# A change to a kernel

A Trainium2 kernel in raw Bass. Each change is traced through the code before it is run; then its result is given, and at the end why.

## The inputs

From the reference program:

~~~python
kernel_name = 'mk_adaln_ffn_d2_seqx_r8_9b0f8c'
~~~

The reference program's inputs, by name, type and shape:

~~~text
x: float32 [64, 32, 512]
cond_128: float32 [64, 128]
fside_S_0: float32 [32]
L0_cond_W0: float32 [128, 128]
L0_cond_b0: float32 [128]
L0_cond_W1: float32 [128, 128]
L0_cond_b1: float32 [128]
L0_cond_W2: float32 [128, 8]
L0_cond_b2: float32 [8]
L0_cond_weight: float32 [8, 32, 32, 1]
L0_cond_bias_k: float32 [8, 32]
L0_ffn_gate_w: int32 [512, 1792]
L0_ffn_gate_z: int32 [4, 1792]
L0_ffn_gate_s: float32 [4, 1792]
L0_ffn_up_w: int32 [512, 1792]
L0_ffn_up_z: int32 [4, 1792]
L0_ffn_up_s: float32 [4, 1792]
L0_ffn_down_w: int32 [1792, 512]
L0_ffn_down_z: int32 [14, 512]
L0_ffn_down_s: float32 [14, 512]
L1_cond_weight: float32 [32, 8, 9]
L1_cond_c_weight: float32 [32, 128]
L1_ffn_gate: float32 [8, 16]
L1_ffn_kernel: float32 [512, 512]
L1_ffn_bias: float32 [512]
L1_ffn_lora_A: float32 [16, 32, 512]
L1_ffn_lora_B: float32 [16, 512, 32]
L1_ffn_lora_A_shared: float32 [32, 512]
L1_ffn_lora_B_shared: float32 [512, 32]
~~~

## The kernel

This version passes the check below. Parts that the changes do not touch are left out, as marked.

~~~python
from contextlib import ExitStack
import concourse.bass as bass
from concourse import mybir
F32 = mybir.dt.float32
F32R = mybir.dt.float32r
I32 = mybir.dt.int32
ALU = mybir.AluOpType
ACT = mybir.ActivationFunctionType
AX = mybir.AxisListType
P = 128
B, S, H = 64, 32, 512
I = 1792
G = H // P
IT = I // P
TOK = 512
TB = B * S // TOK
BB = TOK // S
UNITS = TB * IT
PH = 4
C = H // P
KX = 8
NL, R = 16, 32
GB = 8
QB = 4
NQ = B // QB
BANKS = 8
LAG = 2
HBUF = LAG + 1
SLOTS = 4
AHEAD = 5
MIX_AT = 8
START = dict(w0=128, w1=128, w2=KX, emb=B, cw=128, b0=1, b1=1, fside=1, b2=KX, conv=3 * 128)
KEEP = dict(ident=128, delta=32, wmix=2 * 32, gate=4 * GB, sgu=IT * 2 * G, sd=C * IT, bias=C, bk=32, sha=PH * R)
def spans(widths):
    at, out = 0, {}
    for name, w in widths.items():
        out[name] = (at, at + w)
        at += w
    return out, at
START_AT, START_W = spans(START)
KEEP_AT, KEEP_W = spans(KEEP)
def ring_order():
    out = []
    def add(engine, *tile):
        out.append((tile, engine))
    def codes(it):
        for kind in range(3):
            add("dve", "zero", it, kind)
    codes(0)
    add("act", "hid", 0)
    codes(1)
    add("act", "hid", 1)
    add("act", "logit")
    add("dve", "ctx")
    codes(2)
    add("dve", "att")
    codes(3)
    add("act", "agg", 0)
    for c in range(G):
        add("dve", "mix", 0, c)
    for it in range(4, AHEAD):
        codes(it)
    for u in range(UNITS + LAG):
        tb, it = divmod(u, IT)
        for g in range(G):
            prep = u + AHEAD < IT
            if u < UNITS:
                add("act" if g == 0 else "dve", "gate", u, g)
                if g == 2 and tb + 1 < TB and MIX_AT < it <= MIX_AT + G:
                    add("dve", "mix", tb + 1, it - MIX_AT - 1)
                if g == 1 and prep:
                    add("dve", "zero", u + AHEAD, 0)
                add("act" if g == 0 else "dve", "up", u, g)
                if g in (1, 2) and prep:
                    add("dve", "zero", u + AHEAD, g)
            if u >= LAG:
                add("act", "down", u - LAG, g)
            if g == 0 and tb + 1 < TB and it == MIX_AT:
                add("act", "agg", tb + 1)
    add("dve", "turn", 0)
    for q in range(NQ + 5):
        if q + 1 < NQ:
            add("dve", "turn", q + 1)
        if q < NQ:
            add("dve", "conv", q)
        if 1 <= q <= NQ:
            add("dve", "back", q - 1)
        if 1 <= q <= 2:
            add("dve", "lora_a", 2 * q - 2)
            add("dve", "lora_a", 2 * q - 1)
            add("dve", "lora_b", q - 1)
        if q >= 4 and q % 4 == 0 and q // 4 <= TB:
            add("dve", "ax", q // 4 - 1)
        if q >= 5 and (q - 5) // 4 < TB:
            add("dve", "lin", (q - 5) // 4, (q - 5) % 4)
    return out
def ffn_block_kernel(nc, start, keep, codes, zeros, x_rows, x_phase, k_raw, lora_a, lora_b, shared_b, out):
    ring = ring_order()
    place = {tile: n for n, (tile, _) in enumerate(ring)}
    turns = {"act": 0, "dve": 0}
    freed_at = []
    for _, engine in ring:
        turns[engine] += 1
        freed_at.append((engine, turns[engine]))
    with ExitStack() as ctx:
        def sb(name, shape, dt=F32):
            return ctx.enter_context(nc.sbuf_tensor(name, shape, dt))
        def sem(name):
            return ctx.enter_context(nc.semaphore(name))
        psum = ctx.enter_context(nc.psum_tensor("psum", [P, BANKS, 512], F32))
        wgu = sb("wgu", [P, IT * 2 * G * P], F32R)
        wd = sb("wd", [P, IT * C * P], F32R)
        mixed = sb("mixed", [P, 2, 2, G * TOK], F32R)
        hid = sb("hid", [P, HBUF, 2, TOK], F32R)
        resid = sb("resid", [P, B, PH, S])
        acc = sb("acc", [P, 2, 2, TOK])
        part = sb("part", [P, 3, TOK])
        blocks = sb("blocks", [P, BB // 4, P])
        load = sb("load", [P, 5120])
        abf = sb("abf", [KX, TOK])
        abr = sb("abr", [64, TOK], F32R)
        convw = sb("convw", [P, 2, 3 * P], F32R)
        kc = sb("kc", [P, KEEP_W])
        onesr = sb("onesr", [64, P], F32R)
        identr = sb("identr", [3 * IT, 3 * IT], F32R)
        ones = sb("ones", [1, B])
        attrep = sb("attrep", [P, 2, B])
        att_t = sb("att_t", [KX, B])
        ctxb = sb("ctxb", [P, B])
        soft = sb("soft", [B, 4 + KX])
        def kept(name, rows=P):
            a, b = KEEP_AT[name]
            return kc[0:rows, a:b]
# ... lines 134 to 139 left out
        acc_f = acc[:, :, :, :].rearrange("p a b t -> p (a b t)")
        def first(name, rows=P):
            a, b = START_AT[name]
            return acc_f[0:rows, a:b]
        att_wide = acc_f[0:B, 1024:1280]
        zeros_i = acc_f[0:3 * IT, 1280:1792].bitcast(I32)
        hid_t = acc_f[:, 1792:1920].rearrange("p (n b) -> p n b", n=2)
        zeros_r = wgu_v[0:3 * IT, IT - 1, 1, :, :].rearrange("p g i -> p (g i)")
        stage = load[:, 0:2048].rearrange("p (s n) -> p s n", s=SLOTS)
        xrow = load[:, 2048:4096].rearrange("p (t h) -> p t h", t=4)
        chooser = load[:, 4096:5120].rearrange("p (k n) -> p k n", k=2)
        k_f = load[:, 0:2048]
        la_f = load[:, 2048:4096].rearrange("p (k n) -> p k n", k=4)
        lb_f = load[:, 0:2048].rearrange("p (k n) -> p k n", k=4)
        shb_f = blocks[64:96, :, :].rearrange("p a b -> p (a b)")
        kr = wgu[:, 0:4096].rearrange("p (h k c m) -> p h k c m", h=2, k=PH, c=C)
        ar = wgu[:, 4096:7168].rearrange("p (h k t r) -> p h k t r", h=2, k=PH, t=TB)
        br = wgu[0:96, 7168:11264].rearrange("p (h t c m) -> p h t c m", h=2, t=TB, c=C)
        cin = wd[:, 0:2 * 2 * QB * 130].rearrange("p (s h b m) -> p s h b m", s=2, h=2, b=QB)
        cout = acc_f[:, 0:1024].rearrange("p (s b m) -> p s b m", s=2, b=QB)
        gsel = acc_f[:, 1024:2048].rearrange("p (k n) -> p k n", k=4)
        lin_in = mixed[:, :, :, :].rearrange("p s h (b k o) -> p s h b k o", b=BB, k=PH)
        axr = hid[0:96, :, :, :]
        staged = part
        start_in, keep_in, zeros_in = sem("start_in"), sem("keep_in"), sem("zeros_in")
        codes_in = [sem(f"codes_in{s}") for s in range(SLOTS)]
        rows_in = sem("rows_in")
        resid_in = [sem(f"resid_in{t}") for t in range(TB)]
# ... lines 168 to 170 left out
        freed = {"act": sem("freed_act"), "dve": sem("freed_dve")}
        memsets = sem("memsets")
        zeros_ready = sem("zeros_ready")
        hid_ready = sem("hid_ready")
        negmax_ready, exp_ready = sem("negmax_ready"), sem("exp_ready")
        dve_chain = sem("dve_chain")
        att_ready = sem("att_ready")
        chooser_ready = sem("chooser_ready")
        ab_hi, ab_lo = sem("ab_hi"), sem("ab_lo")
        conv_hi, conv_lo = sem("conv_hi"), sem("conv_lo")
        mix_hi = sem("mix_hi")
        silu_done, prod_done, hid_hi, hid_lo = sem("silu_done"), sem("prod_done"), sem("hid_hi"), sem("hid_lo")
        added = sem("added")
        k_hi, k_lo = sem("k_hi"), sem("k_lo")
        pads = sem("pads")
        turn_hi, back_hi, la_hi, lb_hi, ax_hi = (sem("turn_hi"), sem("back_hi"), sem("la_hi"),
                                                 sem("lb_hi"), sem("ax_hi"))
        sh_hi, sh_lo = sem("sh_hi"), sem("sh_lo")
        gsel_ready = sem("gsel_ready")
        def bank(*tile):
            return psum[:, place[tile] % BANKS, :]
        def is_filled(eng, *tile):
            eng.wait_ge(filled, place[tile] + 1)
        def is_freed(eng, *tile):
            engine, count = freed_at[place[tile]]
            eng.wait_ge(freed[engine], count)
        def choose(eng, tb):
            if tb:
                is_filled(eng, "agg", tb - 1)
            for k in range(2):
                a = attrep[:, k, tb * BB:(tb + 1) * BB].unsqueeze(2).to_broadcast([P, BB, S])
                d = kept("delta").unsqueeze(1).to_broadcast([P, BB, S])
                eng.tensor_tensor(chooser[:, k, :].rearrange("p (b i) -> p b i", b=BB), a, d, ALU.mult)
            if tb:
                eng.wait_ge(ab_lo, tb)
            a = att_t[:, tb * BB:(tb + 1) * BB].unsqueeze(2).to_broadcast([KX, BB, S])
            b = kept("bk", KX).unsqueeze(1).to_broadcast([KX, BB, S])
            eng.tensor_tensor(abf[:, :].rearrange("k (b o) -> k b o", b=BB), a, b, ALU.mult)\
               .then_inc(chooser_ready, 1)
        block = ctx.enter_context(nc.Block())
        @block.sync
        def _(sp):
            def load_codes(it):
                for n in range(3 * it, 3 * it + 3):
                    if n >= SLOTS:
                        is_freed(sp, "zero", *divmod(n - SLOTS, 3))
                    sp.dma_start(stage[:, n % SLOTS, :].bitcast(I32), codes[n]).then_inc(codes_in[n % SLOTS], 16)
            def load_rows(tb):
                if tb:
                    sp.wait_ge(filled, place[("mix", tb - 1, G - 1)] + 1)
                sp.dma_start(xrow, x_rows[tb]).then_inc(rows_in, 16)
            sp.dma_start(zeros_i, zeros).then_inc(zeros_in, 16)
            load_codes(0)
            load_rows(0)
            load_codes(1)
            sp.dma_start(resid[:, 0:BB, :, :], x_phase[:, 0:BB]).then_inc(resid_in[0], 16)
            for it in range(2, IT):
                load_codes(it)
                if it == 3:
                    load_rows(1)
            for tb in range(1, TB):
                sp.dma_start(resid[:, tb * BB:(tb + 1) * BB, :, :],
                             x_phase[:, tb * BB:(tb + 1) * BB]).then_inc(resid_in[tb], 16)
            for tb in range(2, TB):
                load_rows(tb)
            sp.wait_ge(filled, place[("mix", TB - 1, G - 1)] + 1)
            is_freed(sp, "agg", TB - 1)
            sp.dma_start(k_f, k_raw).then_inc(k_in, 16)
            sp.dma_start(la_f, lora_a).then_inc(la_in, 16)
            sp.dma_start(shb_f, shared_b).then_inc(shb_in, 16)
            sp.wait_ge(k_lo, 1)
            sp.dma_start(lb_f, lora_b).then_inc(lb_in, 16)
            for n in range(TB * C):
                tb, c = divmod(n, C)
                is_freed(sp, "lin", tb, c)
                sp.dma_start(out[tb, c], staged[:, n % 3, :]).then_inc(stored[n % 3], 16)
            for s in range(3):
                sp.wait_ge(stored[s], 16 * len(range(s, TB * C, 3)))
        @block.tensor
        def _(pe):
            def claim(*tile):
                n = place[tile]
                if n >= BANKS:
                    engine, count = freed_at[n - BANKS]
                    pe.wait_ge(freed[engine], count)
                return psum[:, n % BANKS, :]
            def spread_zeros(it, kind):
                t = claim("zero", it, kind)
                r = kind * IT + it
                pe.matmul(t, identr[:, r:r + 1].to_broadcast([3 * IT, P]), zeros_r,
                          start=True, stop=True).then_inc(filled, 1)
            def aggregate(tb):
                t = claim("agg", tb)
                pe.wait_ge(chooser_ready, tb + 1)
                for n in range(4):
                    for k in range(2):
                        last = pe.matmul(t[:, n * S:(n + 1) * S], chooser[:, k, n * P:(n + 1) * P],
                                         kept("wmix").rearrange("p (k o) -> p k o", k=2)[:, k, :],
                                         start=(k == 0), stop=(k == 1))
                last.then_inc(filled, 1)
            def mix(tb, c):
                t = claim("mix", tb, c)
                if c == 0:
                    pe.wait_ge(rows_in, 16 * (tb + 1))
                    pe.wait_ge(ab_lo, tb + 1)
                    is_freed(pe, "agg", tb)
                pe.matmul(t, onesr[:, :], abr[:, :], start=True, stop=False)
                for n in range(4):
                    last = pe.matmul(t[:, n * P:(n + 1) * P], xrow[:, n, c * P:(c + 1) * P],
# ... lines 280 to 303 left out
            def turn(q):
                t = claim("turn", q)
                tb = q * QB // BB
                pe.wait_ge(added, (tb + 1) * IT * C)
                for j in range(QB):
                    last = pe.transpose(t[:, j * P:(j + 1) * P],
                                        resid[:, q * QB + j, :, :].rearrange("p k o -> p (k o)"), ident)
                last.then_inc(filled, 1)
# ... lines 312 to 323 left out
            def turn_back(q):
                t = claim("back", q)
                is_freed(pe, "conv", q)
                for j in range(QB):
                    last = pe.transpose(t[:, j * P:(j + 1) * P], cout[:, q % 2, j, :], ident)
                last.then_inc(filled, 1)
# ... lines 330 to 338 left out
            def gate_b(half):
                t = claim("lora_b", half)
                if half == 0:
                    pe.wait_ge(lb_in, 16)
                for n in range(4):
                    last = pe.matmul(t, gsel[:, n, half * P:(half + 1) * P], lb_f[:, n, :],
                                     start=(n == 0), stop=(n == 3))
                last.then_inc(filled, 1)
            THREE = ((0, 0), (0, 1), (1, 0))
# ... lines 348 to 360 left out
            def linear(tb, c):
                t = claim("lin", tb, c)
                if tb == 0 and c == 0:
                    pe.wait_ge(k_lo, 1)
                    is_freed(pe, "lora_b", 1)
                    pe.wait_ge(sh_lo, 2)
                n = 0
                for k in range(PH):
                    for w, x in THREE:
                        pe.matmul(t, kr[:, w, k, c, :], lin_in[:, tb % 2, x, :, k, :],
                                  start=(n == 0), stop=False)
                        n += 1
                if c == 0:
                    is_freed(pe, "ax", tb)
                for n, (w, x) in enumerate(THREE):
                    last = pe.matmul(t, br[:, w, tb, c, :], axr[:, tb % 2, x, :], start=False, stop=(n == 2))
                last.then_inc(filled, 1)
            pe.wait_ge(zeros_ready, 1)
            for (kind, *at), _ in ring:
                if kind == "hid" and at[0] == 0:
                    pe.wait_ge(start_in, 16)
                    pe.matmul(claim("hid", 0)[:, 0:B], first("w0"), first("emb"),
                              start=True, stop=True).then_inc(filled, 1)
                elif kind == "hid":
                    pe.wait_ge(hid_ready, 1)
                    pe.matmul(claim("hid", 1)[:, 0:B], first("w1"), hid_t[:, 0, :],
                              start=True, stop=True).then_inc(filled, 1)
                elif kind == "logit":
                    t = claim("logit")[0:B, 0:KX]
                    pe.wait_ge(hid_ready, 2)
                    pe.wait_ge(memsets, 4)
                    pe.matmul(t, hid_t[:, 1, :], first("w2"), start=True, stop=False)
                    pe.matmul(t, ones[:, :], first("b2", 1), start=False, stop=True).then_inc(filled, 1)
                elif kind == "ctx":
                    pe.matmul(claim("ctx")[:, 0:B], first("cw"), first("emb"),
# ... lines 396 to 429 left out
                    linear(*at)
        @block.scalar
        def _(act):
            act.dma_start(acc_f[:, 0:START_W], start).then_inc(start_in, 16)
            act.dma_start(kc[:, :], keep).then_inc(keep_in, 16)
            act.wait_ge(start_in, 16)
            for n, b in enumerate(("b0", "b1")):
                is_filled(act, "hid", n)
                act.activation(hid_t[:, n, :], bank("hid", n)[:, 0:B], ACT.Gelu, bias=first(b))\
                   .then_inc(freed["act"], 1)
                act.wait_ge(freed["act"], n + 1)
                act.sem_inc(hid_ready, 1)
            act.wait_ge(negmax_ready, 1)
            act.activation(soft[:, 4:4 + KX], bank("logit")[0:B, 0:KX], ACT.Exp, bias=soft[:, 1:2],
                           accum_out=soft[:, 2:3]).then_inc(freed["act"], 1)
            act.activation(convw[:, 0, :], first("conv"), ACT.Copy).then_inc(conv_hi, 1)
            def bias_hi(tb):
                act.wait_ge(chooser_ready, tb + 1)
                act.wait_ge(memsets, 4)
                if tb:
                    act.wait_ge(filled, place[("mix", tb - 1, G - 1)] + 1)
                act.activation(abr[0:KX, :], abf[:, :], ACT.Copy).then_inc(ab_hi, 1)
            def mixed_hi(tb, c):
                is_filled(act, "mix", tb, c)
                act.activation(mixed_v[:, tb % 2, 0, c, :], bank("mix", tb, c), ACT.Copy).then_inc(mix_hi, 1)
            def silu(u):
                is_freed(act, "gate", u, G - 1)
                g = acc[:, u % 2, 0, :]
                act.activation(g, g, ACT.Silu).then_inc(silu_done, 1)
            def first_group(u, kind):
                name = ("gate", "up")[kind]
                is_filled(act, name, u, 0)
                if u >= 2:
                    act.wait_ge(hid_lo, u - 1)
                act.activation(acc[:, u % 2, kind, :], bank(name, u, 0), ACT.Copy,
                               scale=sgu[:, u % IT, kind, 0:1]).then_inc(freed["act"], 1)
            def product_hi(u):
                act.wait_ge(prod_done, u + 1)
                act.activation(hid[:, u % HBUF, 0, :], acc[:, u % 2, 1, :], ACT.Copy).then_inc(hid_hi, 1)
            def scale_down(u, c):
                n = u * C + c
                is_filled(act, "down", u, c)
                if n >= 3:
                    act.wait_ge(added, n - 2)
                act.activation(part[:, n % 3, :], bank("down", u, c), ACT.Copy,
                               scale=sd[:, c, u % IT:u % IT + 1]).then_inc(freed["act"], 1)
            def place_blocks(tb):
                is_filled(act, "agg", tb)
                if tb:
                    act.wait_ge(filled, place[("mix", tb - 1, G - 1)] + 1)
                t = bank("agg", tb)[:, 0:4 * S].rearrange("p (n o) -> p n o", n=4)
                for j in range(4):
                    r = slice(S * j, S * j + S)
                    last = act.activation(blocks[r, :, r], t[r], ACT.Copy)
                last.then_inc(freed["act"], 1)
            bias_hi(0)
            place_blocks(0)
            for c in range(G):
                mixed_hi(0, c)
            for u in range(UNITS + LAG):
                tb, it = divmod(u, IT)
                if u < UNITS:
                    first_group(u, 0)
                if 1 <= u <= UNITS:
                    silu(u - 1)
                if u < UNITS:
                    first_group(u, 1)
                if 1 <= u <= UNITS:
                    product_hi(u - 1)
                if tb + 1 < TB and MIX_AT < it <= MIX_AT + G:
                    mixed_hi(tb + 1, it - MIX_AT - 1)
                for c in range(C):
                    if u >= LAG:
                        scale_down(u - LAG, c)
                    if c == 0 and tb + 1 < TB and it == MIX_AT:
                        place_blocks(tb + 1)
                if tb + 1 < TB and it == MIX_AT - 1:
                    bias_hi(tb + 1)
            def turned_hi(q):
                is_filled(act, "turn", q)
                if q == 0:
                    act.wait_ge(pads, 1)
                act.activation(cin[:, q % 2, 0, :, 1:1 + P],
                               bank("turn", q).rearrange("p (b m) -> p b m", b=QB), ACT.Copy)\
                   .then_inc(turn_hi, 1)
            def back_in_hi(q):
                is_filled(act, "back", q)
                act.activation(lin_in[:, (q // 4) % 2, 0, (q % 4) * QB:(q % 4 + 1) * QB, :, :],
                               bank("back", q).rearrange("p (b k o) -> p b k o", b=QB, k=PH), ACT.Copy)\
                   .then_inc(back_hi, 1)
            is_filled(act, "down", UNITS - 1, C - 1)
            for (kind, *at), _ in ring[place[("turn", 0)]:]:
                if kind == "turn":
                    turned_hi(*at)
                    if at[0] == 1:
                        act.wait_ge(k_in, 16)
# ... lines 526 to 550 left out
                elif kind == "ax":
                    tb = at[0]
                    is_filled(act, "ax", tb)
                    t = bank("ax", tb)
                    act.wait_ge(pads, 3)
                    act.activation(axr[0:32, tb % 2, 0, 0:256], t[0:32, 0:256], ACT.Copy)
                    act.activation(axr[32:64, tb % 2, 0, 256:512], t[32:64, 256:512], ACT.Copy)
                    act.activation(axr[64:96, tb % 2, 0, :], t[64:96, :], ACT.Copy).then_inc(ax_hi, 1)
        @block.gpsimd
        def _(pool):
            pool.memset(ones[:, :], 1.0).then_inc(memsets, 1)
            pool.memset(onesr[:, :].bitcast(F32), 1.0).then_inc(memsets, 1)
            pool.memset(abr[:, :].bitcast(F32), 0.0).then_inc(memsets, 1)
            pool.memset(blocks[:, :, :], 0.0).then_inc(memsets, 1)
            for u in range(UNITS):
                tb = u // IT
                if u % IT == 0:
                    pool.wait_ge(resid_in[tb], 16)
                if u % IT == 2 and tb + 1 < TB:
                    choose(pool, tb + 1)
                for c in range(C):
                    n = u * C + c
                    is_freed(pool, "down", u, c)
                    if n >= C:
                        pool.wait_ge(added, n - C + 1)
                    r = resid[:, tb * BB:(tb + 1) * BB, c, :]
                    pool.tensor_tensor(r, r, part[:, n % 3, :].rearrange("p (b o) -> p b o", b=BB),
                                       ALU.add).then_inc(added, 1)
            pool.memset(cin[:, :, :, :, 0:130:129].rearrange("p s h b e -> p (s h b) e").bitcast(F32), 0.0)\
                .then_inc(pads, 1)
            pool.wait_ge(pads, 1)
            pool.memset(axr[0:32, :, :, 256:512].bitcast(F32), 0.0).then_inc(pads, 1)
            pool.wait_ge(pads, 2)
            pool.memset(axr[32:64, :, :, 0:256].bitcast(F32), 0.0).then_inc(pads, 1)
        @block.vector
        def _(dve):
            steps = [0]
            def chain(ins):
                steps[0] += 1
                ins.then_inc(dve_chain, 1)
                dve.wait_ge(dve_chain, steps[0])
            def split_codes(it, kind):
                is_filled(dve, "zero", it, kind)
                n = 3 * it + kind
                dve.wait_ge(codes_in[n % SLOTS], 16 * (n // SLOTS + 1))
                if it == IT - 1 and kind == 1:
                    is_filled(dve, "zero", IT - 1, 2)
                dst = wgu_v[:, it, kind, :, :] if kind < 2 else wd_v[:, it, :, :]
                dve.tensor_tensor(dst.rearrange("p a b -> p (a b)"),
                                  stage[:, n % SLOTS, :].bitcast(I32),
                                  bank("zero", it, kind), ALU.subtract).then_inc(freed["dve"], 1)
            def bias_lo(tb):
                dve.wait_ge(ab_hi, tb + 1)
                dve.tensor_tensor(abr[32:32 + KX, :], abf[:, :], abr[0:KX, :], ALU.subtract)\
                   .then_inc(ab_lo, 1)
            def mixed_lo(tb, c):
                dve.wait_ge(mix_hi, tb * G + c + 1)
                dve.tensor_tensor(mixed_v[:, tb % 2, 1, c, :], bank("mix", tb, c),
                                  mixed_v[:, tb % 2, 0, c, :], ALU.subtract).then_inc(freed["dve"], 1)
            def add_group(u, kind, g):
                name = ("gate", "up")[kind]
                is_filled(dve, name, u, g)
                is_freed(dve, name, u, g - 1)
                a = acc[:, u % 2, kind, :]
                dve.scalar_tensor_tensor(a, bank(name, u, g), sgu[:, u % IT, kind, g:g + 1], a,
                                         ALU.mult, ALU.add).then_inc(freed["dve"], 1)
            def product(u):
                dve.wait_ge(silu_done, u + 1)
                is_freed(dve, "up", u, G - 1)
                dve.tensor_tensor(acc[:, u % 2, 1, :], acc[:, u % 2, 0, :], acc[:, u % 2, 1, :],
                                  ALU.mult).then_inc(prod_done, 1)
            def product_lo(u):
                dve.wait_ge(hid_hi, u + 1)
                dve.tensor_tensor(hid[:, u % HBUF, 1, :], acc[:, u % 2, 1, :], hid[:, u % HBUF, 0, :],
                                  ALU.subtract).then_inc(hid_lo, 1)
            dve.wait_ge(zeros_in, 16)
            dve.tensor_copy(zeros_r, zeros_i)
            dve.wait_ge(keep_in, 16)
            dve.tensor_copy(identr[:, :], ident[0:3 * IT, 0:3 * IT]).then_inc(zeros_ready, 1)
            for it in range(2):
                for kind in range(3):
                    split_codes(it, kind)
            is_filled(dve, "logit")
            chain(dve.reduce_max(soft[:, 0:1], bank("logit")[0:B, 0:KX], AX.X))
            dve.tensor_scalar(soft[:, 1:2], soft[:, 0:1], -1.0, None, ALU.mult).then_inc(negmax_ready, 1)
            is_filled(dve, "ctx")
            dve.tensor_scalar(ctxb[:, :], bank("ctx")[:, 0:B], first("fside"), None, ALU.add)\
               .then_inc(freed["dve"], 1)
            split_codes(2, 0)
            is_freed(dve, "logit")
            chain(dve.reciprocal(soft[:, 3:4], soft[:, 2:3]))
            dve.tensor_scalar(att_wide.rearrange("b (k i) -> b k i", k=KX),
                              soft[:, 4:4 + KX].unsqueeze(2).to_broadcast([B, KX, R]), soft[:, 3:4], None,
                              ALU.mult).then_inc(att_ready, 1)
            split_codes(2, 1)
            split_codes(2, 2)
            is_filled(dve, "att")
            dve.tensor_copy(attrep[:, :, :].rearrange("p k b -> p (k b)"), bank("att")[:, 0:2 * B])
            dve.tensor_copy(att_t[:, :], bank("att")[0:KX, 2 * B:3 * B]).then_inc(freed["dve"], 1)
            is_freed(dve, "att")
            choose(dve, 0)
            dve.wait_ge(memsets, 4)
            bias_lo(0)
            for kind in range(3):
                split_codes(3, kind)
            dve.wait_ge(conv_hi, 1)
            dve.tensor_tensor(convw[:, 1, :], first("conv"), convw[:, 0, :], ALU.subtract).then_inc(conv_lo, 1)
            for c in range(G):
                mixed_lo(0, c)
            for it in range(4, AHEAD):
                for kind in range(3):
                    split_codes(it, kind)
            for u in range(UNITS + 1):
# ... lines 664 to 683 left out
                        split_codes(u + AHEAD, 2)
                    add_group(u, 0, 3)
                    add_group(u, 1, 3)
                if tb + 1 < TB and it == MIX_AT - 1:
                    bias_lo(tb + 1)
            dve.wait_ge(hid_lo, UNITS)
            dve.tensor_tensor(gsel.rearrange("p k (b r) -> p (k b) r", r=R),
                              kept("gate").unsqueeze(2).to_broadcast([P, 4 * GB, R]),
                              kept("delta").unsqueeze(1).to_broadcast([P, 4 * GB, R]), ALU.mult)\
               .then_inc(gsel_ready, 1)
            is_filled(dve, "down", UNITS - 1, C - 1)
            for (kind, *at), _ in ring[place[("turn", 0)]:]:
                if kind == "turn":
                    q = at[0]
                    dve.wait_ge(turn_hi, q + 1)
                    dve.tensor_tensor(cin[:, q % 2, 1, :, 1:1 + P],
                                      bank("turn", q).rearrange("p (b m) -> p b m", b=QB),
                                      cin[:, q % 2, 0, :, 1:1 + P], ALU.subtract).then_inc(freed["dve"], 1)
                    if q == 2:
                        dve.wait_ge(k_hi, 1)
# ... lines 704 to 771 left out
def lay_out(d):
    import numpy as np
    def padded(a, rows=P):
        a = a.reshape(a.shape[0], -1)
        return np.concatenate([a, np.zeros((rows - a.shape[0], a.shape[1]), a.dtype)]) if a.shape[0] < rows else a
    def phase_cols(a):
        return a.reshape(*a.shape[:-1], P, C).swapaxes(-1, -2)
    x = d["x"]
    conv = np.zeros((3, PH, S, PH, S), np.float32)
# ... lines 781 to 789 left out
    start = dict(
        w0=d["L0_cond_W0"], w1=d["L0_cond_W1"], w2=d["L0_cond_W2"], emb=d["cond_128"].T,
        cw=np.tile(d["L1_cond_c_weight"].T, (1, PH)), b0=d["L0_cond_b0"][:, None], b1=d["L0_cond_b1"][:, None],
        fside=np.tile(d["fside_S_0"], PH)[:, None], b2=d["L0_cond_b2"][None, :],
        conv=conv.reshape(3, P, P).transpose(1, 0, 2))
    sgu = np.stack([d["L0_ffn_gate_s"], d["L0_ffn_up_s"]])
    keep = dict(
        ident=np.eye(P, dtype=np.float32), delta=np.tile(np.eye(S, dtype=np.float32), (P // S, 1)),
# ... lines 798 to 801 left out
        bias=d["L1_ffn_bias"].reshape(P, C), bk=d["L0_cond_bias_k"],
# ... lines 803 to 806 left out
    codes = np.concatenate([guw, dw], axis=2).reshape(IT, P, 3, 512).transpose(0, 2, 1, 3).reshape(3 * IT, P, 512)
    guz = np.stack([d["L0_ffn_gate_z"], d["L0_ffn_up_z"]]).reshape(2, G, IT, P).transpose(0, 2, 1, 3)
    zeros = np.concatenate([guz.reshape(2 * IT, 512), phase_cols(d["L0_ffn_down_z"]).reshape(IT, 512)])
# ... lines 810 to 813 left out
    arrays = dict(
        start=np.concatenate([padded(start[n]) for n in START], axis=1),
        keep=np.concatenate([padded(keep[n]) for n in KEEP], axis=1),
        codes=codes, zeros=zeros, x_rows=x.reshape(TB, 4, P, H).transpose(0, 2, 1, 3),
        x_phase=x.reshape(B, S, P, PH).transpose(2, 0, 3, 1), k_raw=k, lora_a=la.reshape(P, 4, H),
        lora_b=lb, shared_b=shb)
    return {n: np.ascontiguousarray(a) for n, a in arrays.items()}
def kernel(**inputs):
# ... lines 822 to 826 left out
    args = [nc.dram_tensor(n, a.shape, mybir.dt.from_np(a.dtype), kind="ExternalInput").ap()
            for n, a in arrays.items()]
    out = nc.dram_tensor("out", (TB, C, P, TOK), F32, kind="ExternalOutput").ap()
# ... lines 830 to 834 left out
~~~

## The check

Each version is built for the chip and then run in the instruction-level simulator with its race detector on. The run must end, and the outputs must be finite and agree with the reference within bounds. A version can fail by a data race, a semaphore race, a deadlock, NaN or inf, wrong values, a read of memory that it has not written, or a refusal by the build. The simulator fills memory that was never written with NaN and refuses most reads of bytes that still belong to an earlier tile. The race detector takes semaphore waits and drains, with what follows from them, as order. Queue order serves between TensorE's matmuls and transposes, except in the row-tile case below; on another engine it does not order a compute instruction's write after an earlier compute instruction's read, whatever the distance. It also counts as data races, when nothing orders them, two engines on one PSUM bank and 32-partition quadrant, reads included; two matmuls from different row tiles of one tiling mode into one bank and quadrant; and two Pool instructions in which different Q7 cores both read or both write the same 16 partitions, the cores being counted from each operand's start partition. A wait on an engine's compute instruction covers its earlier compute instructions. Most reads of SBUF or PSUM bytes last written under another tensor's name are refused, padding included.

## Change 1, to the kernel above

~~~diff
--- before.py
+++ after.py
@@ -29,7 +29,8 @@
 SLOTS = 4
 AHEAD = 5
 MIX_AT = 8
-START = dict(w0=128, w1=128, w2=KX, emb=B, cw=128, b0=1, b1=1, fside=1, b2=KX, conv=3 * 128)
+START = dict(w0=128, emb=B, b0=1, w1=128, b1=1, w2=KX, b2=KX, cw=128, fside=1)
+CONV_W = 3 * P
 KEEP = dict(ident=128, delta=32, wmix=2 * 32, gate=4 * GB, sgu=IT * 2 * G, sd=C * IT, bias=C, bk=32, sha=PH * R)
 def spans(widths):
     at, out = 0, {}
@@ -48,19 +49,18 @@
             add("dve", "zero", it, kind)
     codes(0)
     add("act", "hid", 0)
-    codes(1)
     add("act", "hid", 1)
     add("act", "logit")
     add("dve", "ctx")
-    codes(2)
     add("dve", "att")
-    codes(3)
     add("act", "agg", 0)
+    codes(1)
     for c in range(G):
         add("dve", "mix", 0, c)
-    for it in range(4, AHEAD):
+    for it in range(2, AHEAD):
+        add("act", "agg", it - 1)
         codes(it)
-    for u in range(UNITS + LAG):
+    for u in range(UNITS + LAG - 1):
         tb, it = divmod(u, IT)
         for g in range(G):
             prep = u + AHEAD < IT
@@ -75,14 +75,15 @@
                     add("dve", "zero", u + AHEAD, g)
             if u >= LAG:
                 add("act", "down", u - LAG, g)
-            if g == 0 and tb + 1 < TB and it == MIX_AT:
-                add("act", "agg", tb + 1)
     add("dve", "turn", 0)
     for q in range(NQ + 5):
         if q + 1 < NQ:
             add("dve", "turn", q + 1)
         if q < NQ:
             add("dve", "conv", q)
+        if q == 0:
+            for c in range(C):
+                add("act", "down", UNITS - 1, c)
         if 1 <= q <= NQ:
             add("dve", "back", q - 1)
         if 1 <= q <= 2:
@@ -94,7 +95,7 @@
         if q >= 5 and (q - 5) // 4 < TB:
             add("dve", "lin", (q - 5) // 4, (q - 5) % 4)
     return out
-def ffn_block_kernel(nc, start, keep, codes, zeros, x_rows, x_phase, k_raw, lora_a, lora_b, shared_b, out):
+def ffn_block_kernel(nc, start, keep, conv, codes, zeros, x_rows, x_phase, k_raw, lora_a, lora_b, shared_b, out):
     ring = ring_order()
     place = {tile: n for n, (tile, _) in enumerate(ring)}
     turns = {"act": 0, "dve": 0}
@@ -117,7 +118,7 @@
         part = sb("part", [P, 3, TOK])
         blocks = sb("blocks", [P, BB // 4, P])
         load = sb("load", [P, 5120])
-        abf = sb("abf", [KX, TOK])
+        agg = sb("agg", [P, TB * 4, S])
         abr = sb("abr", [64, TOK], F32R)
         convw = sb("convw", [P, 2, 3 * P], F32R)
         kc = sb("kc", [P, KEEP_W])
@@ -143,11 +144,14 @@
             return acc_f[0:rows, a:b]
         att_wide = acc_f[0:B, 1024:1280]
         zeros_i = acc_f[0:3 * IT, 1280:1792].bitcast(I32)
+        def abf(tb):
+            return acc_f[0:KX, 1280:1792] if tb == 0 else load[0:KX, 4096:4608]
         hid_t = acc_f[:, 1792:1920].rearrange("p (n b) -> p n b", n=2)
         zeros_r = wgu_v[0:3 * IT, IT - 1, 1, :, :].rearrange("p g i -> p (g i)")
         stage = load[:, 0:2048].rearrange("p (s n) -> p s n", s=SLOTS)
         xrow = load[:, 2048:4096].rearrange("p (t h) -> p t h", t=4)
         chooser = load[:, 4096:5120].rearrange("p (k n) -> p k n", k=2)
+        conv_f = acc_f[:, 512:512 + CONV_W]
         k_f = load[:, 0:2048]
         la_f = load[:, 2048:4096].rearrange("p (k n) -> p k n", k=4)
         lb_f = load[:, 0:2048].rearrange("p (k n) -> p k n", k=4)
@@ -155,13 +159,13 @@
         kr = wgu[:, 0:4096].rearrange("p (h k c m) -> p h k c m", h=2, k=PH, c=C)
         ar = wgu[:, 4096:7168].rearrange("p (h k t r) -> p h k t r", h=2, k=PH, t=TB)
         br = wgu[0:96, 7168:11264].rearrange("p (h t c m) -> p h t c m", h=2, t=TB, c=C)
-        cin = wd[:, 0:2 * 2 * QB * 130].rearrange("p (s h b m) -> p s h b m", s=2, h=2, b=QB)
+        cin = wgu[:, 11264:11264 + 2 * 2 * QB * 130].rearrange("p (s h b m) -> p s h b m", s=2, h=2, b=QB)
         cout = acc_f[:, 0:1024].rearrange("p (s b m) -> p s b m", s=2, b=QB)
         gsel = acc_f[:, 1024:2048].rearrange("p (k n) -> p k n", k=4)
         lin_in = mixed[:, :, :, :].rearrange("p s h (b k o) -> p s h b k o", b=BB, k=PH)
         axr = hid[0:96, :, :, :]
         staged = part
-        start_in, keep_in, zeros_in = sem("start_in"), sem("keep_in"), sem("zeros_in")
+        start_in, keep_in, zeros_in, conv_in = sem("start_in"), sem("keep_in"), sem("zeros_in"), sem("conv_in")
         codes_in = [sem(f"codes_in{s}") for s in range(SLOTS)]
         rows_in = sem("rows_in")
         resid_in = [sem(f"resid_in{t}") for t in range(TB)]
@@ -171,18 +175,21 @@
         freed = {"act": sem("freed_act"), "dve": sem("freed_dve")}
         memsets = sem("memsets")
         zeros_ready = sem("zeros_ready")
-        hid_ready = sem("hid_ready")
+        warm = sem("warm")
         negmax_ready, exp_ready = sem("negmax_ready"), sem("exp_ready")
         dve_chain = sem("dve_chain")
         att_ready = sem("att_ready")
         chooser_ready = sem("chooser_ready")
+        abf_ready = sem("abf_ready")
         ab_hi, ab_lo = sem("ab_hi"), sem("ab_lo")
         conv_hi, conv_lo = sem("conv_hi"), sem("conv_lo")
         mix_hi = sem("mix_hi")
+        blocks_ready = sem("blocks_ready")
         silu_done, prod_done, hid_hi, hid_lo = sem("silu_done"), sem("prod_done"), sem("hid_hi"), sem("hid_lo")
         added = sem("added")
         k_hi, k_lo = sem("k_hi"), sem("k_lo")
         pads = sem("pads")
+        ax_pads = sem("ax_pads")
         turn_hi, back_hi, la_hi, lb_hi, ax_hi = (sem("turn_hi"), sem("back_hi"), sem("la_hi"),
                                                  sem("lb_hi"), sem("ax_hi"))
         sh_hi, sh_lo = sem("sh_hi"), sem("sh_lo")
@@ -200,13 +207,8 @@
             for k in range(2):
                 a = attrep[:, k, tb * BB:(tb + 1) * BB].unsqueeze(2).to_broadcast([P, BB, S])
                 d = kept("delta").unsqueeze(1).to_broadcast([P, BB, S])
-                eng.tensor_tensor(chooser[:, k, :].rearrange("p (b i) -> p b i", b=BB), a, d, ALU.mult)
-            if tb:
-                eng.wait_ge(ab_lo, tb)
-            a = att_t[:, tb * BB:(tb + 1) * BB].unsqueeze(2).to_broadcast([KX, BB, S])
-            b = kept("bk", KX).unsqueeze(1).to_broadcast([KX, BB, S])
-            eng.tensor_tensor(abf[:, :].rearrange("k (b o) -> k b o", b=BB), a, b, ALU.mult)\
-               .then_inc(chooser_ready, 1)
+                last = eng.tensor_tensor(chooser[:, k, :].rearrange("p (b i) -> p b i", b=BB), a, d, ALU.mult)
+            last.then_inc(chooser_ready, 1)
         block = ctx.enter_context(nc.Block())
         @block.sync
         def _(sp):
@@ -219,14 +221,16 @@
                 if tb:
                     sp.wait_ge(filled, place[("mix", tb - 1, G - 1)] + 1)
                 sp.dma_start(xrow, x_rows[tb]).then_inc(rows_in, 16)
-            sp.dma_start(zeros_i, zeros).then_inc(zeros_in, 16)
+            sp.dma_start(acc_f[:, 0:START_W], start).then_inc(start_in, 16)
             load_codes(0)
             load_rows(0)
             load_codes(1)
-            sp.dma_start(resid[:, 0:BB, :, :], x_phase[:, 0:BB]).then_inc(resid_in[0], 16)
+            sp.dma_start(conv_f, conv).then_inc(conv_in, 16)
             for it in range(2, IT):
                 load_codes(it)
-                if it == 3:
+                if it == 4:
+                    sp.dma_start(resid[:, 0:BB, :, :], x_phase[:, 0:BB]).then_inc(resid_in[0], 16)
+                if it == 9:
                     load_rows(1)
             for tb in range(1, TB):
                 sp.dma_start(resid[:, tb * BB:(tb + 1) * BB, :, :],
@@ -234,7 +238,6 @@
             for tb in range(2, TB):
                 load_rows(tb)
             sp.wait_ge(filled, place[("mix", TB - 1, G - 1)] + 1)
-            is_freed(sp, "agg", TB - 1)
             sp.dma_start(k_f, k_raw).then_inc(k_in, 16)
             sp.dma_start(la_f, lora_a).then_inc(la_in, 16)
             sp.dma_start(shb_f, shared_b).then_inc(shb_in, 16)
@@ -273,7 +276,7 @@
                 if c == 0:
                     pe.wait_ge(rows_in, 16 * (tb + 1))
                     pe.wait_ge(ab_lo, tb + 1)
-                    is_freed(pe, "agg", tb)
+                    pe.wait_ge(blocks_ready, tb + 1)
                 pe.matmul(t, onesr[:, :], abr[:, :], start=True, stop=False)
                 for n in range(4):
                     last = pe.matmul(t[:, n * P:(n + 1) * P], xrow[:, n, c * P:(c + 1) * P],
@@ -382,12 +385,12 @@
                     pe.matmul(claim("hid", 0)[:, 0:B], first("w0"), first("emb"),
                               start=True, stop=True).then_inc(filled, 1)
                 elif kind == "hid":
-                    pe.wait_ge(hid_ready, 1)
+                    is_freed(pe, "hid", 0)
                     pe.matmul(claim("hid", 1)[:, 0:B], first("w1"), hid_t[:, 0, :],
                               start=True, stop=True).then_inc(filled, 1)
                 elif kind == "logit":
                     t = claim("logit")[0:B, 0:KX]
-                    pe.wait_ge(hid_ready, 2)
+                    is_freed(pe, "hid", 1)
                     pe.wait_ge(memsets, 4)
                     pe.matmul(t, hid_t[:, 1, :], first("w2"), start=True, stop=False)
                     pe.matmul(t, ones[:, :], first("b2", 1), start=False, stop=True).then_inc(filled, 1)
@@ -430,25 +433,26 @@
                     linear(*at)
         @block.scalar
         def _(act):
-            act.dma_start(acc_f[:, 0:START_W], start).then_inc(start_in, 16)
             act.dma_start(kc[:, :], keep).then_inc(keep_in, 16)
+            act.dma_start(zeros_i, zeros).then_inc(zeros_in, 16)
+            act.wait_ge(memsets, 1)
+            act.activation(soft[0:1, 0:1], ones[0:1, 0:1], ACT.Gelu).then_inc(warm, 1)
             act.wait_ge(start_in, 16)
             for n, b in enumerate(("b0", "b1")):
                 is_filled(act, "hid", n)
                 act.activation(hid_t[:, n, :], bank("hid", n)[:, 0:B], ACT.Gelu, bias=first(b))\
                    .then_inc(freed["act"], 1)
-                act.wait_ge(freed["act"], n + 1)
-                act.sem_inc(hid_ready, 1)
+            act.wait_ge(warm, 1)
+            act.activation(soft[0:1, 0:1], ones[0:1, 0:1], ACT.Exp).then_inc(warm, 1)
             act.wait_ge(negmax_ready, 1)
             act.activation(soft[:, 4:4 + KX], bank("logit")[0:B, 0:KX], ACT.Exp, bias=soft[:, 1:2],
                            accum_out=soft[:, 2:3]).then_inc(freed["act"], 1)
-            act.activation(convw[:, 0, :], first("conv"), ACT.Copy).then_inc(conv_hi, 1)
             def bias_hi(tb):
-                act.wait_ge(chooser_ready, tb + 1)
+                act.wait_ge(abf_ready, tb + 1)
                 act.wait_ge(memsets, 4)
                 if tb:
                     act.wait_ge(filled, place[("mix", tb - 1, G - 1)] + 1)
-                act.activation(abr[0:KX, :], abf[:, :], ACT.Copy).then_inc(ab_hi, 1)
+                act.activation(abr[0:KX, :], abf(tb), ACT.Copy).then_inc(ab_hi, 1)
             def mixed_hi(tb, c):
                 is_filled(act, "mix", tb, c)
                 act.activation(mixed_v[:, tb % 2, 0, c, :], bank("mix", tb, c), ACT.Copy).then_inc(mix_hi, 1)
@@ -473,20 +477,29 @@
                     act.wait_ge(added, n - 2)
                 act.activation(part[:, n % 3, :], bank("down", u, c), ACT.Copy,
                                scale=sd[:, c, u % IT:u % IT + 1]).then_inc(freed["act"], 1)
+            def keep_blocks(tb):
+                is_filled(act, "agg", tb)
+                act.activation(agg[:, 4 * tb:4 * tb + 4, :],
+                               bank("agg", tb)[:, 0:4 * S].rearrange("p (n o) -> p n o", n=4), ACT.Copy)\
+                   .then_inc(freed["act"], 1)
             def place_blocks(tb):
-                is_filled(act, "agg", tb)
+                is_freed(act, "agg", tb)
                 if tb:
                     act.wait_ge(filled, place[("mix", tb - 1, G - 1)] + 1)
-                t = bank("agg", tb)[:, 0:4 * S].rearrange("p (n o) -> p n o", n=4)
                 for j in range(4):
                     r = slice(S * j, S * j + S)
-                    last = act.activation(blocks[r, :, r], t[r], ACT.Copy)
-                last.then_inc(freed["act"], 1)
+                    last = act.activation(blocks[r, :, r], agg[r, 4 * tb:4 * tb + 4, :], ACT.Copy)
+                last.then_inc(blocks_ready, 1)
             bias_hi(0)
+            keep_blocks(0)
             place_blocks(0)
             for c in range(G):
                 mixed_hi(0, c)
-            for u in range(UNITS + LAG):
+            act.wait_ge(conv_in, 16)
+            act.activation(convw[:, 0, :], conv_f, ACT.Copy).then_inc(conv_hi, 1)
+            for tb in range(1, TB):
+                keep_blocks(tb)
+            for u in range(UNITS + 1):
                 tb, it = divmod(u, IT)
                 if u < UNITS:
                     first_group(u, 0)
@@ -494,16 +507,18 @@
                     silu(u - 1)
                 if u < UNITS:
                     first_group(u, 1)
+                if u >= LAG:
+                    scale_down(u - LAG, 0)
                 if 1 <= u <= UNITS:
                     product_hi(u - 1)
                 if tb + 1 < TB and MIX_AT < it <= MIX_AT + G:
                     mixed_hi(tb + 1, it - MIX_AT - 1)
-                for c in range(C):
+                for c in range(1, C):
                     if u >= LAG:
                         scale_down(u - LAG, c)
-                    if c == 0 and tb + 1 < TB and it == MIX_AT:
-                        place_blocks(tb + 1)
-                if tb + 1 < TB and it == MIX_AT - 1:
+                if tb + 1 < TB and it == MIX_AT:
+                    place_blocks(tb + 1)
+                if tb + 1 < TB and it == MIX_AT - 2:
                     bias_hi(tb + 1)
             def turned_hi(q):
                 is_filled(act, "turn", q)
@@ -517,9 +532,10 @@
                 act.activation(lin_in[:, (q // 4) % 2, 0, (q % 4) * QB:(q % 4 + 1) * QB, :, :],
                                bank("back", q).rearrange("p (b k o) -> p b k o", b=QB, k=PH), ACT.Copy)\
                    .then_inc(back_hi, 1)
-            is_filled(act, "down", UNITS - 1, C - 1)
             for (kind, *at), _ in ring[place[("turn", 0)]:]:
-                if kind == "turn":
+                if kind == "down":
+                    scale_down(*at)
+                elif kind == "turn":
                     turned_hi(*at)
                     if at[0] == 1:
                         act.wait_ge(k_in, 16)
@@ -552,7 +568,7 @@
                     tb = at[0]
                     is_filled(act, "ax", tb)
                     t = bank("ax", tb)
-                    act.wait_ge(pads, 3)
+                    act.wait_ge(ax_pads, 2)
                     act.activation(axr[0:32, tb % 2, 0, 0:256], t[0:32, 0:256], ACT.Copy)
                     act.activation(axr[32:64, tb % 2, 0, 256:512], t[32:64, 256:512], ACT.Copy)
                     act.activation(axr[64:96, tb % 2, 0, :], t[64:96, :], ACT.Copy).then_inc(ax_hi, 1)
@@ -562,12 +578,14 @@
             pool.memset(onesr[:, :].bitcast(F32), 1.0).then_inc(memsets, 1)
             pool.memset(abr[:, :].bitcast(F32), 0.0).then_inc(memsets, 1)
             pool.memset(blocks[:, :, :], 0.0).then_inc(memsets, 1)
+            is_freed(pool, "att")
+            pool.wait_ge(keep_in, 16)
+            for tb in range(1, TB):
+                choose(pool, tb)
             for u in range(UNITS):
                 tb = u // IT
                 if u % IT == 0:
                     pool.wait_ge(resid_in[tb], 16)
-                if u % IT == 2 and tb + 1 < TB:
-                    choose(pool, tb + 1)
                 for c in range(C):
                     n = u * C + c
                     is_freed(pool, "down", u, c)
@@ -576,12 +594,10 @@
                     r = resid[:, tb * BB:(tb + 1) * BB, c, :]
                     pool.tensor_tensor(r, r, part[:, n % 3, :].rearrange("p (b o) -> p b o", b=BB),
                                        ALU.add).then_inc(added, 1)
-            pool.memset(cin[:, :, :, :, 0:130:129].rearrange("p s h b e -> p (s h b) e").bitcast(F32), 0.0)\
-                .then_inc(pads, 1)
-            pool.wait_ge(pads, 1)
-            pool.memset(axr[0:32, :, :, 256:512].bitcast(F32), 0.0).then_inc(pads, 1)
-            pool.wait_ge(pads, 2)
-            pool.memset(axr[32:64, :, :, 0:256].bitcast(F32), 0.0).then_inc(pads, 1)
+            pool.wait_ge(added, UNITS * C)
+            pool.memset(axr[0:32, :, :, 256:512].bitcast(F32), 0.0).then_inc(ax_pads, 1)
+            pool.wait_ge(ax_pads, 1)
+            pool.memset(axr[32:64, :, :, 0:256].bitcast(F32), 0.0).then_inc(ax_pads, 1)
         @block.vector
         def _(dve):
             steps = [0]
@@ -599,9 +615,18 @@
                 dve.tensor_tensor(dst.rearrange("p a b -> p (a b)"),
                                   stage[:, n % SLOTS, :].bitcast(I32),
                                   bank("zero", it, kind), ALU.subtract).then_inc(freed["dve"], 1)
+            def bias(tb):
+                if tb == 1:
+                    is_filled(dve, "agg", TB - 1)
+                if tb:
+                    dve.wait_ge(ab_lo, tb)
+                a = att_t[:, tb * BB:(tb + 1) * BB].unsqueeze(2).to_broadcast([KX, BB, S])
+                b = kept("bk", KX).unsqueeze(1).to_broadcast([KX, BB, S])
+                dve.tensor_tensor(abf(tb).rearrange("k (b o) -> k b o", b=BB), a, b, ALU.mult)\
+                   .then_inc(abf_ready, 1)
             def bias_lo(tb):
                 dve.wait_ge(ab_hi, tb + 1)
-                dve.tensor_tensor(abr[32:32 + KX, :], abf[:, :], abr[0:KX, :], ALU.subtract)\
+                dve.tensor_tensor(abr[32:32 + KX, :], abf(tb), abr[0:KX, :], ALU.subtract)\
                    .then_inc(ab_lo, 1)
             def mixed_lo(tb, c):
                 dve.wait_ge(mix_hi, tb * G + c + 1)
@@ -627,37 +652,35 @@
             dve.tensor_copy(zeros_r, zeros_i)
             dve.wait_ge(keep_in, 16)
             dve.tensor_copy(identr[:, :], ident[0:3 * IT, 0:3 * IT]).then_inc(zeros_ready, 1)
-            for it in range(2):
-                for kind in range(3):
-                    split_codes(it, kind)
+            for kind in range(3):
+                split_codes(0, kind)
             is_filled(dve, "logit")
+            dve.wait_ge(warm, 2)
             chain(dve.reduce_max(soft[:, 0:1], bank("logit")[0:B, 0:KX], AX.X))
             dve.tensor_scalar(soft[:, 1:2], soft[:, 0:1], -1.0, None, ALU.mult).then_inc(negmax_ready, 1)
             is_filled(dve, "ctx")
             dve.tensor_scalar(ctxb[:, :], bank("ctx")[:, 0:B], first("fside"), None, ALU.add)\
                .then_inc(freed["dve"], 1)
-            split_codes(2, 0)
             is_freed(dve, "logit")
             chain(dve.reciprocal(soft[:, 3:4], soft[:, 2:3]))
             dve.tensor_scalar(att_wide.rearrange("b (k i) -> b k i", k=KX),
                               soft[:, 4:4 + KX].unsqueeze(2).to_broadcast([B, KX, R]), soft[:, 3:4], None,
                               ALU.mult).then_inc(att_ready, 1)
-            split_codes(2, 1)
-            split_codes(2, 2)
             is_filled(dve, "att")
             dve.tensor_copy(attrep[:, :, :].rearrange("p k b -> p (k b)"), bank("att")[:, 0:2 * B])
             dve.tensor_copy(att_t[:, :], bank("att")[0:KX, 2 * B:3 * B]).then_inc(freed["dve"], 1)
             is_freed(dve, "att")
             choose(dve, 0)
+            bias(0)
             dve.wait_ge(memsets, 4)
             bias_lo(0)
             for kind in range(3):
-                split_codes(3, kind)
-            dve.wait_ge(conv_hi, 1)
-            dve.tensor_tensor(convw[:, 1, :], first("conv"), convw[:, 0, :], ALU.subtract).then_inc(conv_lo, 1)
+                split_codes(1, kind)
             for c in range(G):
                 mixed_lo(0, c)
-            for it in range(4, AHEAD):
+            dve.wait_ge(conv_hi, 1)
+            dve.tensor_tensor(convw[:, 1, :], conv_f, convw[:, 0, :], ALU.subtract).then_inc(conv_lo, 1)
+            for it in range(2, AHEAD):
                 for kind in range(3):
                     split_codes(it, kind)
             for u in range(UNITS + 1):
@@ -684,14 +707,18 @@
                         split_codes(u + AHEAD, 2)
                     add_group(u, 0, 3)
                     add_group(u, 1, 3)
+                if tb + 1 < TB and it == MIX_AT - 2:
+                    bias(tb + 1)
                 if tb + 1 < TB and it == MIX_AT - 1:
                     bias_lo(tb + 1)
+                if u == UNITS - 1:
+                    dve.memset(cin[:, :, :, :, 0:130:129].rearrange("p s h b e -> p (s h b) e").bitcast(F32),
+                               0.0).then_inc(pads, 1)
             dve.wait_ge(hid_lo, UNITS)
             dve.tensor_tensor(gsel.rearrange("p k (b r) -> p (k b) r", r=R),
                               kept("gate").unsqueeze(2).to_broadcast([P, 4 * GB, R]),
                               kept("delta").unsqueeze(1).to_broadcast([P, 4 * GB, R]), ALU.mult)\
                .then_inc(gsel_ready, 1)
-            is_filled(dve, "down", UNITS - 1, C - 1)
             for (kind, *at), _ in ring[place[("turn", 0)]:]:
                 if kind == "turn":
                     q = at[0]
@@ -790,8 +817,7 @@
     start = dict(
         w0=d["L0_cond_W0"], w1=d["L0_cond_W1"], w2=d["L0_cond_W2"], emb=d["cond_128"].T,
         cw=np.tile(d["L1_cond_c_weight"].T, (1, PH)), b0=d["L0_cond_b0"][:, None], b1=d["L0_cond_b1"][:, None],
-        fside=np.tile(d["fside_S_0"], PH)[:, None], b2=d["L0_cond_b2"][None, :],
-        conv=conv.reshape(3, P, P).transpose(1, 0, 2))
+        fside=np.tile(d["fside_S_0"], PH)[:, None], b2=d["L0_cond_b2"][None, :])
     sgu = np.stack([d["L0_ffn_gate_s"], d["L0_ffn_up_s"]])
     keep = dict(
         ident=np.eye(P, dtype=np.float32), delta=np.tile(np.eye(S, dtype=np.float32), (P // S, 1)),
@@ -814,7 +840,7 @@
     arrays = dict(
         start=np.concatenate([padded(start[n]) for n in START], axis=1),
         keep=np.concatenate([padded(keep[n]) for n in KEEP], axis=1),
-        codes=codes, zeros=zeros, x_rows=x.reshape(TB, 4, P, H).transpose(0, 2, 1, 3),
+        conv=conv.reshape(3, P, P).transpose(1, 0, 2).reshape(P, CONV_W), codes=codes, zeros=zeros, x_rows=x.reshape(TB, 4, P, H).transpose(0, 2, 1, 3),
         x_phase=x.reshape(B, S, P, PH).transpose(2, 0, 3, 1), k_raw=k, lora_a=la.reshape(P, 4, H),
         lora_b=lb, shared_b=shb)
     return {n: np.ascontiguousarray(a) for n, a in arrays.items()}
~~~

### Trace

1. The diff in order.
- START is reordered without conv; CONV_W = 384.
- The ring moves codes, places agg 1..3 before units, and sends down(55) behind conv 0.
- The signature gains conv.
- `agg` [128,16,32] replaces `abf`; abf becomes a view of acc_f or load.
- conv_f and cin (now in wgu) are views.
- Semaphores: conv_in, warm, abf_ready, blocks_ready and ax_pads are new; hid_ready goes.
- choose loses its bias part.
- SP: start, conv, later resid and rows 1, and one wait less.
- PE: mix waits on blocks_ready, hid on freed.
- ACT: warm-ups, keep_blocks, tail downs, reordered scale_down.
- Pool: early choose, axr pads.
- DVE: reordered start, bias, cin memset.
- Host: conv array.

2. Views of acc_f. START widths give 128+64+1+128+1+8+8+128+1 = 467. conv_f is 512:896, att_wide 1024:1280, zeros_i and abf(0) 1280:1792, hid_t 1792:1920. Only abf(0) overlaps, on zeros_i. Does bias(0) overwrite it while `tensor_copy(zeros_r, zeros_i)` still reads? The next copy increments zeros_ready, PE waits for it, and DVE then waits on filled for zero(0,0). Ordered by that round trip. `agg` takes 512 fp32, exactly what `abf` took.

3. Ring start, TB = 4: zero(0) 0..2, hid 3,4, logit 5, ctx 6, att 7, agg0 8, zero(1) 9..11, mix 12..15, agg1 16, zero(2) 17..19, agg2 20, zero(3) 21..23, agg3 24, zero(4) 25..27, gate(0,0) 28, up(0,0) 29. DVE frees zero(0), ctx, att, zero(1), mix, zero(2..4), as its code does. ACT frees hid, hid, logit, agg0, agg1..3, then gate(0,0), and its code has keep_blocks 1..3 before units. The counts agree.

4. Can the start lock? agg0 needs chooser_ready 1, from DVE after att. DVE then does bias(0); ACT's `bias_hi(0)` waits abf_ready 1; bias_lo gives ab_lo 1. mix also needs blocks_ready 1, after keep_blocks(0). ACT waits conv_in after mixed_hi, and SP's conv DMA needs only freed zero(0,1). DVE waits conv_hi after mixed_lo. agg3 claims agg1's bank, freed by keep_blocks(1). Every dependency points backward.

5. Warm-ups. The Gelu reads ones after memsets 1, whose first increment is the ones memset. Both write soft[0,0]; the second waits warm 1, and reduce_max waits warm 2. PE uses `is_freed(pe, "hid", 0)`, which signals the activation's completion, so hid_t is ready.

6. Overwriting start and conv. first_group(0,0) writes acc_f 0:512, first_group(0,1) writes 512:1024. Is DVE's convw subtraction still reading conv_f? It precedes split_codes(2..4). up(0,0), place 29, claims place 21, zero(3,0), freed by DVE later than that read. ACT waits filled. ACT's own conv_f read is covered by conv_hi into that DVE chain; b0 and b1 are covered by the hid frees PE waits on. att_wide, abf(0) and hid_t, overwritten from u=1, were finished through filled and ab_lo before mix 0.

7. chooser and abf. Pool's choose(1) waits freed att (which covers attrep's copy), keep_in, and filled agg0; choose(2) waits agg1, choose(3) agg2. The single buffer is never overwritten early, and chooser_ready's two engines are ordered by agg0. `bias(1)` writes load[0:8,4096:4608], inside chooser, after filled agg3, the last chooser read. bias(2) waits ab_lo 2: bias_lo(1) done, and ACT's bias_hi(1) through ab_hi. ACT's write of abr waits for mix(tb-1,3).

8. blocks. keep_blocks copies PSUM to `agg`; place_blocks waits its own freed count, then for tb>0 mix(tb-1,3). Shapes are [32,4,32] on both sides, on one partition range. Is SP's dropped `is_freed agg` needed for shb_f over blocks? mix(3) waited blocks_ready 4, and SP waits mix(3,3) filled, so ACT's write is covered transitively. k_f over stage is covered too, because mix(3) waited ab_lo 4 from DVE.

9. SP order. resid tb 0 follows load_codes(4), which waits at most zero(3,1): before any unit. rows 1 follows load_codes(9), which waits zero(8,1), prepared in u=3; mix(1) comes at u=9. No stall is circular.

10. scale_down(u-2,0) ahead of product_hi(u-1): can it lock? down(u-2,0) needs product_lo(u-2), which needs product_hi(u-2) from ACT's trip u-1. In a steady trip of twelve tiles its bank is index 2, claiming index 6 of the previous trip, a DVE gate. In trip u, product_lo(u-1) waits behind that, but PE needs nothing from it yet. At u=56 ACT does silu(55), down(54,0), product_hi(55), and the rest of 54. Ring downs in the loop also end at 54. At it 6 ACT's bias_hi meets DVE's bias, and bias_lo follows at it 7. Parts of DVE's loop and of down are left out.

11. Tail. With T = turn 0: turn1 T+1, conv0 T+2, down(55) T+3..T+6, turn2 T+7. down(55,0) claims T-5, down(53,3), already freed by ACT. turn(0) and turn(1) need added 56 only; turn(12) onward needs 224, after down(55) in the ring. ACT takes downs through `if kind == "down"`. No cycle appears. What DVE's partly unprinted tail does on "down" is not shown.

12. cin ends at 11264+2080 = 13344 of 14336, over it 11, 12 and 32 columns of it 13. Does the DVE memset at u=55 race PE? It follows `add_group(u, 1, 3)`, whose filled wait covers every gate and up. ACT waits pads 1 and turn 0 before writing cin; conv reads pads after DVE's turn free. wd stays intact for down(55).

13. The removed waits on down(55). axr aliases hid: Pool waits added 224 before its pads, ACT waits ax_pads 2. `staged` aliases part: lin's last products wait for ax's free, which follows ax_pads 2 and thus every add. gsel waits hid_lo 56. kr and lin_in are written after turn or back fills, past all gate and up reads. cout's writer is left out.

14. Host: the arrays' order, start, keep, conv, codes, matches the new signature; conv is [128,384].

15. Forecast: a pass is expected, with no fault on the printed lines. The riskiest new access is the cin memset over live wgu, closed by the filled wait in `add_group(u, 1, 3)`; next is axr over hid, closed by `pool.wait_ge(added, UNITS * C)`. Residual doubt lies in the unprinted tail lines.

Verdict before the run: it passes the check (chance of passing: 85 in 100).

### Result

The version passed the check.

## Why change 1 passed

A near version failed with a data race:

~~~text
RaceCondition: Serialization hazard (Pool instruction with Q7 core 2 writing SBUF partitions 32-47 then Pool instruction with Q7 core 0 writing SBUF partitions 32-47): the earlier instruction is Pool instruction #239 and engine Pool is only synchronized with Pool instructions through #236 when the current instruction issues; two Q7 cores both reading, or both writing, the same 16 SBUF partitions at the same time can corrupt data and hang the Pool engine (seen on trn2 hardware). Make the Pool engine wait for the earlier instruction's completion before it issues the current one.
Earlier instruction:
[cut]
~~~

From that version to this one:

~~~diff
--- before.py
+++ after.py
@@ -595,5 +595,7 @@
                     pool.tensor_tensor(r, r, part[:, n % 3, :].rearrange("p (b o) -> p b o", b=BB),
                                        ALU.add).then_inc(added, 1)
+            pool.wait_ge(added, UNITS * C)
             pool.memset(axr[0:32, :, :, 256:512].bitcast(F32), 0.0).then_inc(ax_pads, 1)
+            pool.wait_ge(ax_pads, 1)
             pool.memset(axr[32:64, :, :, 0:256].bitcast(F32), 0.0).then_inc(ax_pads, 1)
         @block.vector
~~~

The rule comes from the message and the check: two Pool instructions in which different Q7 cores write the same 16 partitions need a wait between them, cores being counted from the operand's start partition.

The easiest place to break was the end of Pool's stream. The resid adds start at partition 0, so core 2 writes 32-47. `axr[32:64, ...]` starts at 32, so core 0 writes 32-47. The last add, n = 223, waits `added` 220 and the free of down(55,3), whose ACT copy had waited `added` 221, leaving n = 221 to 223 uncovered. The earlier instruction #239 is likely one of these; the pad on `axr[0:32, ...]` uses cores 0 and 1 only.

The old kernel ran the cin memset first, and `pool.wait_ge(pads, 1)` covered the adds before it. Moving that memset to DVE removed this wait. `pool.wait_ge(added, UNITS * C)`, 56 x 4 = 224, now covers every add directly. The near version lacks that line and `pool.wait_ge(ax_pads, 1)`, and it failed. By the check's rule that a wait covers earlier instructions, either alone should order this pair (not run). The two pads write disjoint partitions.

On a chip. No chip run of this version is shown, and a pass in the simulator leaves that open.

The trace in hindsight. Step 12 and the tail check support the pass, but the trace never tested Q7 core mapping, the risk the near version exposed. Step 15 credits the wrong wait in one clause: "axr over hid, closed by `pool.wait_ge(added, UNITS * C)`". The hid reads by down(55) are already behind `is_freed(pool, "down", u, c)`; the quoted wait closes two cores writing partitions 32-47. Step 13 quotes the same wait correctly (224) but only for aliasing. The recounted widths (467), ring places, 56 and 224 and the cin end 13344 hold. Steps 10 to 13 lean on left-out lines of DVE's loop, down and the tail; the result settles those doubts for the simulator.

To carry over. When a Pool instruction and its wait are removed, check whether that wait also separated Pool writes with different start partitions, where different Q7 cores reach the same 16 partitions.
